# A change to a kernel

A Trainium2 kernel in raw Bass. Each change is traced through the code before it is run; then its result is given, and at the end why.

## The inputs

The reference program's inputs, by name, type and shape:

~~~text
L0_attn_hidden_states: float32 [8, 256, 256]
L0_attn_in_proj_w: float32 [4640, 256]
L0_attn_z_bias: float32 [256]
L0_attn_conv_w: float32 [4352, 4]
L0_attn_conv_b: float32 [4352]
L0_attn_D: float32 [32]
L0_attn_out_proj_w: float32 [256, 256]
L0_attn_norm1_w: float32 [256]
L0_attn_norm2_w: float32 [256]
L0_attn_gate_w: float32 [1024, 256]
L0_attn_up_w: float32 [1024, 256]
L0_attn_down_w: float32 [256, 1024]
L0_ffn_W: float32 [256, 256]
L0_ffn_gate_w: float32 [8, 256]
L0_ffn_A: float32 [8, 16, 256]
L0_ffn_B: float32 [8, 256, 16]
L1_attn_Wq: float32 [256, 256]
L1_attn_bq: float32 [256]
L1_attn_Wk: float32 [256, 256]
L1_attn_bk: float32 [256]
L1_attn_Wv: float32 [256, 256]
L1_attn_bv: float32 [256]
L1_attn_Wo: float32 [256, 256]
L1_attn_bo: float32 [256]
L1_ffn_router_w: float32 [64, 256]
L1_ffn_router_bias: float32 [64]
L1_ffn_gate_w: float32 [64, 64, 256]
L1_ffn_up_w: float32 [64, 64, 256]
L1_ffn_down_w: float32 [64, 256, 64]
L1_ffn_sh_gate_w: float32 [2, 256, 256]
L1_ffn_sh_up_w: float32 [2, 256, 256]
L1_ffn_sh_down_w: float32 [2, 256, 256]
~~~

## The kernel

This version passes the check below. Parts that the changes do not touch are left out, as marked.

~~~python
from contextlib import ExitStack
import concourse.bass as bass
from concourse import mybir
ALU = mybir.AluOpType
ACT = mybir.ActivationFunctionType
AX = mybir.AxisListType
F32 = mybir.dt.float32
BF16 = mybir.dt.bfloat16
U32 = mybir.dt.uint32
P = 128
D = 256
DC = D // P
SEQ = 256
TOKENS = 8 * SEQ
GROUP = 512
ROUNDS = TOKENS // GROUP
TILES = GROUP // P
SEQS = GROUP // SEQ
EPS = 1e-5
HEADS = 32
STATE = 64
HEADDIM = D // HEADS
TAPS = 4
# ... lines 24 to 28 left out
FF = 1024
# ... lines 30 to 34 left out
LAG = 5
E1, TOPK, F1, CAP = 64, 4, 64, 32
# ... lines 37 to 42 stand in the diff
    def __init__(self, banks, full, drained):
        self.banks, self.full_sems, self.drained_sems = banks, full, drained
        self.place, self.count, self.bank_of = {}, [0] * len(banks), {}
        self.base = [0] * len(banks)
    def use(self, key, bank, r=0):
        if (key, r) in self.place:
            raise ValueError(f"{key} has its bank already")
        self.place[key, r] = (bank, self.count[bank])
        self.bank_of[key] = bank
        self.count[bank] += 1
# ... lines 53 to 56 left out
    def before(self, key, r):
        b, n = self.place[key, r]
        return self.drained_sems[b], self.base[b] + n + 1
    def full(self, key, r):
        b, n = self.place[key, r]
        return self.full_sems[b], self.base[b] + n + 1
    def drained(self, key, r):
        b, n = self.place[key, r]
        return self.drained_sems[b], self.base[b] + n + 2
    def fills(self, key, r=None):
        return self.full_sems[self.bank_of[key] if r is None else self.place[key, r][0]]
    def drains(self, key, r=None):
        return self.drained_sems[self.bank_of[key] if r is None else self.place[key, r][0]]
class Signal:
    def __init__(self, sem, per):
        self.sem, self.per = sem, per
    def at(self, r, n):
        return r * self.per + n
def sandwich(nc, A, out):
    with ExitStack() as ctx:
        def sb(name, shape, dt=F32):
            return ctx.enter_context(nc.sbuf_tensor(name, shape, dt))
        def sem(name):
            return ctx.enter_context(nc.semaphore(name))
        consts_cast = sem("consts_cast")
        settled = sem("settled")
        def settle(eng):
            eng.sem_inc(settled, 1)
        def signal(name, per):
            return Signal(sem(name), per)
        banks = [ctx.enter_context(nc.psum_tensor(f"bank{i}", [P, 512], F32)) for i in (0, 1)]
        both_cb = [ctx.enter_context(nc.psum_tensor(f"bank{i}_{i + 1}", [P, 2, 512], F32)) for i in (2, 4, 6)]
# ... lines 89 to 95 stand in the diff
        sh_dram = nc.dram_tensor("sh_dram", (TOKENS, D), F32, kind="Internal").ap()
        ident = sb("ident", [P, P])
# ... lines 98 to 104 left out
        half = sb("half", [P, TILES])
# ... lines 106 to 116 left out
        w_lb = sb("w_lb", [P, D])
# ... lines 118 to 123 left out
        xin = sb("xin", [P, TILES, D])
        hn = sb("hn", [P, TILES, D])
# ... lines 126 to 128 left out
        h1 = sb("h1", [P, TILES, D])
        cstage = h1[:, :, :].rearrange("p (a t) d -> p a (t d)", a=2)
        x1 = sb("x1", [P, TILES, D])
        tmp = sb("tmp", [P, TILES, D])
        xf = sb("xf", [P, TILES, D])
        stats = sb("stats", [P, TILES, 6])
        mv = sb("mv", [P, TILES, 2])
        ve = sb("ve", [P, TILES])
        rs = sb("rs", [P, TILES])
# ... lines 138 to 143 left out
        sm1 = sb("sm1", [P, TILES])
        sm = sb("sm", [P, TILES])
        hf = sb("hf", [P, FF // P, GROUP])
# ... lines 147 to 169 left out
        ix = sb("ix", [P, TILES, 8], U32)
        ixf0 = sb("ixf0", [P, TILES, 2])
        ixf = sb("ixf", [P, TILES, TOPK])
# ... lines 173 to 185 stand in the diff
        oh0 = sb("oh0", [P, TILES, 2, EXPERTS0])
        wk = sb("wk", [P, TILES, TOPK])
# ... lines 188 to 208 left out
        before = sb("before", [P, TILES + 1, E1], BF16)
# ... lines 210 to 212 left out
        wts = sb("wts", [P, ROUNDS, TILES * TOPK])
# ... lines 214 to 228 left out
        plan = BankPlan(banks, full, drained)
# ... lines 230 to 315 left out
        CREDIT = 16
# ... lines 317 to 357 left out
        top_ready = signal("top_ready", 1)
        top_exp = signal("top_exp", 1)
# ... lines 360 to 366 stand in the diff
        x3_out = sem("x3_out")
        sh_out = sem("sh_out")
        zero_filled = sem("zero_filled")
# ... lines 370 to 372 left out
        EPAIRS = EGROUPS // 2
# ... lines 374 to 376 left out
        ew = pieces(w_in[:, :, :], EG * D) + pieces(x_pad[:, :, :], EG * D) + pieces(w_gu[:, :, :], EG * D) \
# ... lines 378 to 382 left out
        xg = [(xin, hn, xf, x1)[g // 4][:, g % 4, :] for g in range(EGROUPS)]
        xgT = [uT[:, i, :].rearrange("p (g k s) -> p g k s", g=2, k=DC) for i in range(2)]
        small = w_lora[:, :, :].rearrange("p k n -> p (k n)")
        esg = [small[:, i * P:(i + 1) * P].rearrange("p (g f) -> p g f", g=2) for i in range(2)]
        eh = [small[:, (2 + i) * P:(3 + i) * P] for i in range(2)]
# ... lines 388 to 400 stand in the diff
            tail.use(("XG", p), p % 2)
            tail.use(("GU", p), 2 + p % 2)
            tail.use(("HT", p), 4 + p % 2)
            for g in (2 * p, 2 * p + 1):
# ... lines 405 to 436 stand in the diff
            sp.wait_ge(x3_out, 16 * ROUNDS + CREDIT)
            sp.wait_ge(sh_out, 16 * ROUNDS + CREDIT)
# ... lines 439 to 449 stand in the diff
                    pe.wait_ge(xg_in[g], 16)
                pe.wait_ge(*tail.before(("XG", p), 0))
# ... lines 452 to 456 left out
                mm.then_inc(tail.fills(("XG", p)), 1)
            def gate_up(p):
                pe.wait_ge(*tail.drained(("XG", p), 0))
                pe.wait_ge(*tail.before(("GU", p), 0))
                pe.wait_ge(e_in[p], 64)
                for i in range(2):
                    for e in range(EG):
                        rows = slice(CAP * e, CAP * (e + 1))
# ... lines 465 to 467 left out
                mm.then_inc(tail.fills(("GU", p)), 1)
            def turn_hidden(p):
                pe.wait_ge(*tail.drained(("GU", p), 0))
                pe.wait_ge(*tail.before(("HT", p), 0))
                pe.transpose(tail[("HT", p)][:, 0:P], eh[p % 2], ident[:, :]).then_inc(tail.fills(("HT", p)), 1)
            def down(p):
                pe.wait_ge(*tail.drained(("HT", p), 0))
                for g in (2 * p, 2 * p + 1):
                    pe.wait_ge(*tail.before(("YO", g), 0))
                for e in range(EG):
                    rows = slice(CAP * e, CAP * (e + 1))
                    for i in range(2):
# ... lines 480 to 482 left out
                        if e == EG - 1:
                            mm.then_inc(tail.fills(("YO", 2 * p + i)), 1)
            turn(0)
            gate_up(0)
            for p in range(EPAIRS):
                if p + 1 < EPAIRS:
                    turn(p + 1)
                turn_hidden(p)
# ... lines 491 to 507 stand in the diff
                act.activation(xgT[p % 2].rearrange("p g k s -> p (g k s)"), tail[("XG", p)][:, :], ACT.Copy)\
                    .then_inc(tail.drains(("XG", p)), 1)
# ... lines 510 to 513 left out
            def turned_hidden(p):
                act.wait_ge(*tail.full(("HT", p), 0))
                act.activation(ehT[p % 2], tail[("HT", p)][:, 0:P], ACT.Copy).then_inc(tail.drains(("HT", p)), 1)
            turned_tokens(0)
            gate(0)
            for p in range(EPAIRS):
                if p + 1 < EPAIRS:
                    turned_tokens(p + 1)
# ... lines 522 to 547 stand in the diff
                    pool.wait_ge(x3_out, 16 * ROUNDS + CREDIT)
                pool.indirect_dma_start(
                    out=xg[g], out_offset=None, in_=xn_dram,
                    in_offset=bass.IndirectOffsetOnAxis(ap=tidx[:, g:g + 1], axis=0)).then_inc(xg_in[g], 16)
            def scatter(g):
                pool.wait_ge(*tail.drained(("YO", g), 0))
                pool.indirect_dma_start(
# ... lines 555 to 561 stand in the diff
                gather(g)
# ... lines 563 to 573 stand in the diff
                def step(ins):
# ... lines 575 to 585 stand in the diff
                dve.tensor_tensor(eh[p % 2].rearrange("p (g f) -> p g f", g=2), esg[p % 2],
                                  tail[("GU", p)][:, 0:2 * P].rearrange("p (g j) -> p g j", g=2)[:, :, F1:P],
                                  ALU.mult).then_inc(tail.drains(("GU", p)), 1)
            def results(p):
                if p >= 4:
                    dve.wait_ge(y_out[p % 4], 32 * (p // 4))
                for i in range(2):
# ... lines 593 to 635 stand in the diff
        def tok(r, n=GROUP, o=0):
            return slice(r * GROUP + o, r * GROUP + o + n)
        @block.sync
# ... lines 639 to 645 stand in the diff
                              (cstage[:, 1, 0:2 * P], "qkey_mask"),
                              (cstage[:, 0, TRI:512], "earlier"),
                              (row_parts[:, :, :], "row_parts"),
# ... lines 649 to 655 left out
            def load_weights(g):
# ... lines 657 to 663 left out
                if g == 7:
                    sp.dma_start(w_lora[:, :, :], A["w_lora"]).then_inc(w_sem["lora"], 16)
                    sp.dma_start(w_lb[:, :], A["w_lb"]).then_inc(w_sem["lora"], 16)
# ... lines 667 to 678 left out
            def broadcast_rows(r):
# ... lines 680 to 686 left out
                if r > 1:
                    sp.wait_ge(sh_out, 16 * (r - 1) + CREDIT)
                    settle(sp)
                for g in range(2 * PAIRS):
                    p, b = steps[g]
                    h = head_of(p, 0)
                    if g == 3 and r > 0:
                        store_rows(r - 1)
                        sp.wait_ge(x3_out, 16 * r + CREDIT)
# ... lines 696 to 699 left out
                    sp.dma_start(crow[g % CROWS], cum_dram[h:h + 5:4, b, :].unsqueeze(0)
                                 .broadcast_to([P, 2, TRI])).then_inc(crow_in[g % CROWS], 16)
                    if r == 0:
                        load_weights(g)
                        if g == 15:
                            sp.wait_ge(pads_zero, PADS)
                        if g >= 15 and g - 15 < TOKENS * TOPK // GROUP:
                            fill_results(g - 15)
                if r == 0:
                    sp.dma_start(xn_dram[0:1, :], xf[0:1, 0, :]).then_inc(zero_filled, 16)
# ... lines 710 to 717 stand in the diff
                             x1[:, :, :]).then_inc(x3_out, 16)
            def store_shared(r):
                for j in range(2):
                    sp.wait_ge(*plan.drained(("SD", j), r))
                    settle(sp)
# ... lines 723 to 729 stand in the diff
                sp.dma_start(xf[:, :, :], A["x"][tok(r + 1), :]
                             .rearrange("(t p) d -> p t d", p=P)).then_inc(x_ahead, 16)
            def next_x(r):
                sp.wait_ge(x_free.sem, x_free.at(r, 2))
                settle(sp)
# ... lines 735 to 802 left out
        def _(pe):
# ... lines 804 to 822 left out
            def shared_hidden(g, j, d):
                for name, o in (("SG", 2 * g * P), ("SU", SHF + 2 * g * P)):
# ... lines 825 to 832 left out
                    mm.then_inc(plan.fills(key, d), 1)
            def shared_down(j, d, tiles=(0, 1)):
                key = ("SD", j)
                if tiles[0] == 0:
                    for g in range(SHF // P // 2):
                        pe.wait_ge(*plan.drained(("SU", (g, j)), d))
                    pe.wait_ge(*plan.before(key, d))
# ... lines 840 to 844 left out
                if tiles[-1] == 1:
                    mm.then_inc(plan.fills(key, d), 1)
            def positions(d):
                pe.wait_ge(chosen_ready.sem, chosen_ready.at(d, 1))
                pe.wait_ge(*plan.before("pos", d))
                for t in range(TILES):
                    pe.matmul(plan["pos"][:, t * E1:(t + 1) * E1], earlier[:, :], chosen[:, t, :],
                              start=True, stop=False)
                    mm = pe.matmul(plan["pos"][:, t * E1:(t + 1) * E1], ones_bf[:, :], before[:, t, :],
                                   start=False, stop=True)
# ... lines 855 to 864 stand in the diff
            x_cols = [slice(D + c * P, D + (c + 1) * P) for c in range(DC)]
            dt_cols = slice(2 * D, 2 * D + HEADS)
            first_linears(pe, "mix", [("dt", w_in, dt_cols), (("X", 0), w_in, x_cols[0])], 0, -1)
            linear(pe, ("X", 1), w_in, x_cols[1], 0)
            pe.wait_ge(consts_cast, 1)
            for r in range(ROUNDS):
# ... lines 871 to 877 left out
                pe.wait_ge(*plan.before("cumT", r))
# ... lines 879 to 882 left out
                mm.then_inc(plan.fills("cumT"), 1)
# ... lines 884 to 897 left out
                def products(n):
                    p, b, e = uses[n]
                    rows = slice(e * STATE, (e + 1) * STATE)
# ... lines 901 to 906 left out
                def add_y(p, b):
                    pe.wait_ge(*plan.drained(("CB", p, b), r))
                    ns = [2 * step_of[i, b] + e for i in (p - 1, p) for e in range(2)]
                    for i in range(2):
                        for n in ns:
# ... lines 912 to 919 left out
                            else:
                                pe.matmul(y[:, o + P:o + SEQ], x_block(2 * b + 1, q, hq),
                                          s[:, SEQ:TRI], start=False, stop=True,
                                          skip_group_check=True).then_inc(y_added.sem, 1)
# ... lines 924 to 963 left out
                def project_out(c, j):
                    for i in range(2):
                        t = 2 * j + i
                        mm = pe.matmul(plan[("O", j)][:, i * D:(i + 1) * D], yg[:, c, t * P:(t + 1) * P],
                                       w_out[:, c, :], start=c == 0 and i == 0, stop=c == DC - 1,
                                       skip_group_check=True)
# ... lines 970 to 1055 left out
                def scores(n, k):
# ... lines 1057 to 1066 left out
                    if k is not None:
                        bt, ct, et, heads_t = of_pair(k)
                        ot = bt * SEQ
# ... lines 1070 to 1072 left out
                    for half_of_keys in range(2):
                        if n is not None:
                            for i, (h, rows) in enumerate(heads):
                                qh, kh = qT[e][rows, c, o:o + SEQ], kT[e][rows, c, o:o + SEQ]
                                if half_of_keys == 0:
                                    pe.matmul(S[:, i, 0:P], qh[:, 0:P], kh[:, 0:P], start=False, stop=False,
                                              skip_group_check=True)
# ... lines 1080 to 1101 left out
                def add_o(four, parts=(0, 1)):
# ... lines 1103 to 1106 left out
                    for i in parts:
                        for k in (2 * four, 2 * four + 1):
                            b, c, e, heads = of_pair(k)
                            for x, (h, rows) in enumerate(heads):
# ... lines 1111 to 1116 left out
                                else:
                                    mm = pe.matmul(o[:, P:SEQ], v, probs[:, P:SEQ], start=False, stop=True,
                                                   skip_group_check=True)
# ... lines 1120 to 1178 left out
        def _(act):
# ... lines 1180 to 1222 left out
            for r in range(ROUNDS):
                def first_tap(key, dst, j):
                    act.wait_ge(*plan.full(key, r))
                    act.activation(dst, plan[key][:, :], ACT.Identity, bias=conv_b[:, j:j + 1],
                                   scale=conv_w[:, j, TAPS - 1:TAPS]).then_inc(tap0.sem, 1)
# ... lines 1228 to 1260 left out
                def decay(g):
                    p, b = steps[g]
                    for e in range(2):
# ... lines 1264 to 1268 left out
                        act.activation(dec[:, n % 4, 0:SEQ], crow[g % CROWS][:, e, 0:SEQ], ACT.Exp,
                                       bias=cum_tok[:, 2 * b, h:h + 1], scale=-1.0)
                        act.activation(dec[:, n % 4, SEQ:TRI], crow[g % CROWS][:, e, SEQ:TRI], ACT.Exp,
                                       bias=cum_tok[:, 2 * b + 1, h:h + 1], scale=-1.0).then_inc(decayed.sem, 1)
# ... lines 1273 to 1314 left out
                def keep_queries_or_keys(name, c, j):
                    key, cols = (name, c, j), slice(j * HALF, (j + 1) * HALF)
                    act.wait_ge(*plan.full(key, r))
                    for e in range(2):
                        if name == "Q":
                            ins = act.activation(qT[e][:, c, cols], plan.of(key, r)[:, cols], ACT.Identity,
                                                 bias=qbias[:, c, e:e + 1], scale=parity[:, 6 + e:7 + e])
                        else:
                            ins = act.activation(kT[e][:, c, cols], plan.of(key, r)[:, cols], ACT.Identity,
                                                 bias=kbias[:, c, e:e + 1], scale=parity[:, 4 + e:5 + e])
# ... lines 1325 to 1362 left out
        def _(pool):
            def power(n, cols, r):
                pool.wait_ge(var_ready.sem, var_ready.at(r, n))
                pool.tensor_tensor(rs[:, cols], ve[:, cols], half[:, cols], ALU.pow).then_inc(rstd_ready.sem, 1)
            def ahead_power(r, n):
                pool.wait_ge(ahead_var.sem, ahead_var.at(r, n))
                pool.tensor_tensor(rs1[:, :], ve1[:, :], half[:, :], ALU.pow).then_inc(ahead_rstd.sem, 1)
            pool.memset(half[:, :], -0.5).then_inc(pads_zero, 1)
            pool.memset(x_pad[:, :, :], 0.0).then_inc(pads_zero, 1)
            pool.memset(before[:, :, :], 0.0).then_inc(pads_zero, 1)
            pool.memset(table[:, :, :], 0.0).then_inc(pads_zero, 1)
# ... lines 1374 to 1378 left out
            pool.memset(xf[:, :, :], 0.0).then_inc(pads_zero, 1)
            pool.memset(nmax[:, :, :, :], 0.0).then_inc(pads_zero, 1)
            pool.wait_ge(pads_zero, PADS)
# ... lines 1382 to 1394 stand in the diff
            for r in range(ROUNDS):
                for g in range(2 * PAIRS):
                    pool.wait_ge(crow_in[g % CROWS], (r * (2 * PAIRS // CROWS) + g // CROWS) * 16 + 16)
                    settle(pool)
# ... lines 1399 to 1404 left out
                    if g % 2 == 1 and 2 <= p < PAIRS - 1:
# ... lines 1406 to 1409 left out
                        pool.tensor_tensor(x, x, last_product, ALU.add).then_inc(conv_sum.sem, 1)
# ... lines 1411 to 1434 left out
        def _(dve):
# ... lines 1436 to 1488 left out
            count = [0]
            def link(ins):
                count[0] += 1
                ins.then_inc(chain, 1)
                dve.wait_ge(chain, count[0])
# ... lines 1494 to 1582 left out
            def routed_slots(d):
                dve.wait_ge(*plan.full("pos", d))
                dve.tensor_tensor(
                    prod, oh, plan["pos"][:, 0:TILES * E1].rearrange("p (t e) -> p t e", t=TILES)
                    .unsqueeze(2).broadcast_to([P, TILES, TOPK, E1]), ALU.mult).then_inc(plan.drains("pos"), 1)
# ... lines 1588 to 1597 left out
            def routed_top(d):
                link(dve.tensor_reduce(wsum_moe[:, :], lk[:, :, :], AX.X, ALU.max))
                dve.tensor_tensor(lk[:, :, :], lk[:, :, :],
                                  wsum_moe[:, :].unsqueeze(2).broadcast_to([P, TILES, TOPK]),
                                  ALU.subtract).then_inc(top_ready.sem, 1)
            def routed_places(d):
                dve.tensor_tensor(oh_place[:, :, :], place[:, :, :].rearrange("p t k -> p (t k)").unsqueeze(2)
                                  .broadcast_to([P, TILES * TOPK, P]),
                                  iota[:, :].unsqueeze(1).broadcast_to([P, TILES * TOPK, P]),
                                  ALU.is_equal).then_inc(places_ready.sem, 1)
# ... lines 1608 to 1614 stand in the diff
                dve.wait_ge(top_exp.sem, top_exp.at(d, 1))
                link(dve.tensor_reduce(wsum_moe[:, :], wk_moe[:, :, :], AX.X, ALU.add))
                link(dve.reciprocal(wsum_moe[:, :], wsum_moe[:, :]))
                dve.tensor_tensor(wts[:, d, :].rearrange("p (t k) -> p t k", t=TILES),
                                  wk_moe[:, :, :], wsum_moe[:, :].unsqueeze(2).broadcast_to([P, TILES, TOPK]), ALU.mult)
# ... lines 1620 to 1622 left out
            for r in range(ROUNDS):
                norms = [0]
                def ask(variance, cols):
                    norms[0] += 1
                    dve.tensor_scalar(ve[:, cols], variance, EPS, None, ALU.add).then_inc(var_ready.sem, 1)
# ... lines 1628 to 1670 left out
                def tiles(x, cols):
# ... lines 1672 to 1839 left out
                def keep_values(j):
# ... lines 1841 to 1845 left out
                    ins.then_inc(plan.drains(("V", j)), 1)
                def attended(j):
                    dve.wait_ge(*plan.full(("W", j), r))
                    dve.tensor_tensor(h1[:, H[j], :],
                                      plan[("W", j)][:, :].rearrange("p (t d) -> p t d", t=2),
                                      att_rows[:, 1, :].unsqueeze(1).broadcast_to([P, 2, D]),
                                      ALU.add).then_inc(plan.drains(("W", j)), 1)
# ... lines 1853 to 1859 left out
                def routed_moments(j):
                    add_shift(j)
                    moments(tiles(x1, H[j]), H[j])
                    ask(mv[:, H[j], 1], H[j])
                def routed_norm(j):
# ... lines 1865 to 1871 stand in the diff
                    dve.wait_ge(*plan.full(("S", n), r))
                    S = pair_banks(("S", n))
                    col = heads[0][1].start + 16 * (1 - e)
                    for i, cols in enumerate((slice(0, P), slice(P, TRI))):
                        ins = dve.tensor_reduce(nmax[:, n // 4 % 2, i, col:col + 33:32], S[:, :, cols], AX.X,
                                                ALU.max, negate=True)
                    ins.then_inc(plan.drains(("S", n)), 1)
                def keep_maxima(q):
# ... lines 1880 to 1885 left out
                    ins.then_inc(plan.drains(("NM", q)), 1)
                def outputs(f):
# ... lines 1888 to 1891 left out
                    if f == 0 and r > 0:
                        dve.wait_ge(sh_out, 16 * r + CREDIT)
                    flat = tmp[:, e, :]
                    dve.transpose(flat, plan[key][:, 0:SEQ]).then_inc(plan.drains(key), 1)
# ... lines 1896 to 1951 left out
def _layouts(np, i):
# ... lines 1953 to 1961 left out
    low = np.where(q >= k, 0.0, -1e30).astype(f)
    att = [i["L1_attn_" + n] for n in ("Wq", "Wk", "Wv", "Wo")]
    heads = [4 * (4 * (p // 8) + 2 * (p % 2) + e) + p % 8 // 2 for p in range(16) for e in range(2)]
    state = (np.array(heads)[:, None] * 64 + np.arange(64)).ravel()
# ... lines 1966 to 1973 stand in the diff
        "ident": np.eye(128, dtype=f),
        "iota": np.tile(np.arange(128, dtype=f), (128, 1)),
        "parity": np.stack([side * w for w, side in
                            [(1.0, s) for s in (np.arange(128) % 32 < 16, np.arange(128) % 32 >= 16)]
                            + [(1.0, np.arange(128) % 32 == n) for n in (16, 0)]
# ... lines 1979 to 1985 stand in the diff
        "conv_w": np.ascontiguousarray(i["L0_attn_conv_w"][conv_rows].reshape(34, 128, 4).transpose(1, 0, 2)),
        "conv_b": np.ascontiguousarray(i["L0_attn_conv_b"][conv_rows].reshape(34, 128).T),
# ... lines 1988 to 2018 left out
~~~

## The check

Each version is built for the chip and then run in the instruction-level simulator with its race detector on. The run must end, and the outputs must be finite and agree with the reference within bounds. A version can fail by a data race, a semaphore race, a deadlock, NaN or inf, wrong values, a read of memory that it has not written, or a refusal by the build. The simulator fills memory that was never written with NaN and refuses most reads of bytes that still belong to an earlier tile.

## Change 1, to the kernel above

~~~diff
--- before.py
+++ after.py
@@ -37,6 +37,7 @@
 SHF = 512
 SLOTS = E1 * CAP
 NOWHERE = 4 * TOKENS * TOPK
+LANES = P // TOPK
 EG = P // CAP
 EGROUPS = E1 // EG
 class BankPlan:
@@ -89,7 +90,7 @@
         banks += [pair[:, i, :] for pair in both_cb for i in range(2)]
         full = [sem(f"bank_full{i}") for i in range(8)]
         drained = [sem(f"bank_drained{i}") for i in range(8)]
-        xn_dram = nc.dram_tensor("xn_dram", (1 + TOKENS, D), F32, kind="Internal").ap()
+        xn_dram = nc.dram_tensor("xn_dram", (P + TOKENS, D), F32, kind="Internal").ap()
         y_dram = nc.dram_tensor("y_dram", (TOKENS * TOPK, D), F32, kind="Internal").ap()
         cum_dram = nc.dram_tensor("cum_dram", (HEADS, SEQS, TRI), F32, kind="Internal").ap()
         x3_dram = nc.dram_tensor("x3_dram", (TOKENS, D), F32, kind="Internal").ap()
@@ -173,13 +174,12 @@
         group_u = sb("group_u", [P, TILES, TOPK], U32)
         group_f = sb("group_f", [P, TILES, TOPK])
         place = sb("place", [P, TILES, TOPK])
-        row_parts = sb("row_parts", [P, 2, TILES * TOPK])
+        row_parts = sb("row_parts", [P, 3, TILES * TOPK])
         in_group = sb("in_group", [P, TILES * TOPK, EGROUPS])
-        oh_rows = sb("oh_rows", [P, TILES * TOPK, 2, EGROUPS], BF16)
+        oh_rows = sb("oh_rows", [P, TILES * TOPK, 3, EGROUPS], BF16)
         oh_place = yg[:, :, :].rearrange("p c n -> p (c n)").bitcast(BF16).rearrange("p (i q) -> p i q", q=P)
-        table = sb("table", [P, 2, EGROUPS])
+        table = sb("table", [P, 3, EGROUPS])
         row_f = sb("row_f", [P, EGROUPS])
-        row_u = sb("row_u", [P, EGROUPS], U32)
         empty = sb("empty", [P, EGROUPS])
         tidx = sb("tidx", [P, EGROUPS], U32)
         yidx = sb("yidx", [P, EGROUPS], U32)
@@ -360,7 +360,7 @@
         chosen_ready = signal("chosen_ready", 1)
         groups_ready = signal("groups_ready", 1)
         places_ready = signal("places_ready", 1)
-        rows_ready = signal("rows_ready", 2)
+        rows_ready = signal("rows_ready", 3)
         row_chain = signal("row_chain", 1)
         table_chain = sem("table_chain")
         xn_out = sem("xn_out")
@@ -388,13 +388,17 @@
         ehT = [small[:, (4 + i) * P:(5 + i) * P] for i in range(2)]
         yt = [u[:, 2 * i:2 * i + 2, :] for i in range(2)] \
             + [uT_moe[:, i, :].rearrange("p (g d) -> p g d", g=2) for i in range(2)]
-        yk = [hf[:, 2 * s:2 * s + 2, :].rearrange("p a b -> p (a b)").rearrange("p (k d) -> p k d", k=TOPK)
-              for s in range(TILES)]
+        yk = [ew[i].rearrange("p (b d) -> p b d", b=TOPK) for i in range(TOKENS // P)]
+        assert len(yk) <= 3 * (EPAIRS - 2)
         shx = [piece.rearrange("p (a d) -> p a d", a=2)
                for home in (dec[:, :, :], turned_p[:, :, :], xc[:, :, :], sz[:, :, :], yg[:, :, :], w_sgu[:, :, :])
                for piece in pieces(home, 2 * D)]
-        acc = [xin[:, s, :] for s in range(4)]
-        ot = [tmp[:, s, :] for s in range(4)]
+        ot = [tmp[:, s, :] for s in range(4)] + [xin[:, s, :] for s in range(4)]
+        bases = [hn[:, s, :] for s in range(4)]
+        lane_mask, lane_block = w_lb[:, 0:LANES], w_lb[:, LANES:LANES + TOPK]
+        spread = hf[:, 0:4, :].rearrange("p f n -> p (f n)").rearrange("p (t k j) -> p t k j", k=TOPK, j=LANES)
+        stat = [home.rearrange("p a b -> p (a b)").rearrange("p (t b j) -> p t b j", b=TOPK, j=LANES)
+                for home in (h1[:, :, :], hf[:, 6:8, :])]
         tail = BankPlan(banks, full, drained)
         tail.base = plan.count
         for p in range(EPAIRS):
@@ -405,32 +409,38 @@
                 tail.use(("YO", g), 6 + g % 2)
         sums = BankPlan(banks, full, drained)
         sums.base = [n + m for n, m in zip(tail.base, tail.count)]
-        for i in range(TOKENS // P):
-            sums.use(("SUM", i), i % 4)
+        sums.use("lanes", 4)
+        sum_sets = [(2 * q, 2 * q + 1) for q in range(TOKENS // P // 2 - 1)] + [(i,) for i in (TOKENS // P - 2, TOKENS // P - 1)]
+        for q in range(len(sum_sets) - 1):
+            sums.use(("SUM", q), (0, 1, 2, 3, 6, 7, 5, 4)[q])
+        sum_of = {i: sums[("SUM", i // 2)][:, i % 2 * D:(i % 2 + 1) * D] for i in range(TOKENS // P)}
         e_in = [sem(f"e_in{p}") for p in range(EPAIRS)]
         xg_in = [sem(f"xg_in{g}") for g in range(EGROUPS)]
         e_silu = signal("e_silu", EPAIRS)
         y_out = [sem(f"y_out{s}") for s in range(4)]
         tidx_ready = sem("tidx_ready")
         yidx_ready = sem("yidx_ready")
-        yk_in = [sem(f"yk_in{s}") for s in range(TILES)]
+        yk_in = [sem(f"yk_in{i}") for i in range(TOKENS // P)]
         shx_in = [sem(f"shx_in{q}") for q in range(TOKENS // P // 4)]
-        var2 = signal("var2", TOKENS // P)
-        rstd2 = signal("rstd2", TOKENS // P)
-        out_ready = signal("out_ready", TOKENS // P)
-        stored = [sem(f"stored{s}") for s in range(4)]
-        chain2 = signal("dve_chain2", 3 * TOKENS // P)
-        diag = [h1[:, 2 * i:2 * i + 2, :].rearrange("p t (k q) -> p (t k) q", q=P) for i in range(2)]
-        diag_ready = sem("diag_ready")
+        sum_done = sem("sum_done")
+        spread_ready = sem("spread_ready")
+        stat_ready = sem("stat_ready")
+        var2 = sem("var2")
+        rstd2 = sem("rstd2")
+        shift2 = sem("shift2")
+        based = sem("based")
+        out_ready = sem("out_ready")
+        stored = [sem(f"stored{s}") for s in range(len(ot))]
+        chain2 = sem("dve_chain2")
         def load_experts(sp, p):
             for g in (2 * p, 2 * p + 1):
                 sp.dma_start(egu[g], A["w_egu"][:, :, g * EG:(g + 1) * EG, :]).then_inc(e_in[p], 16)
                 rows = slice(g % 2 * F1, g % 2 * F1 + F1)
                 sp.dma_start(edn[p][rows, :, :], A["w_edn"][:, g * EG:(g + 1) * EG, :]).then_inc(e_in[p], 16)
-        def load_results(eng, s, i):
-            eng.dma_start(yk[s].rearrange("p k d -> p (k d)"),
-                          y_dram[i * P * TOPK:(i + 1) * P * TOPK, :].rearrange("(p k) d -> p (k d)", k=TOPK))\
-                              .then_inc(yk_in[s], 16)
+        def load_results(eng, i):
+            eng.dma_start(yk[i].rearrange("p b d -> p (b d)"),
+                          y_dram[i * P * TOPK:(i + 1) * P * TOPK, :].rearrange("(p b) d -> p (b d)", b=TOPK))\
+                              .then_inc(yk_in[i], 16)
         def tail_sync(sp):
             sp.wait_ge(tidx_ready, 1)
             sp.wait_ge(top_ready.sem, top_ready.at(LAST, 1))
@@ -439,11 +449,16 @@
             for i in range(TOKENS // P):
                 for n, sums_dram in enumerate((sh_dram, x3_dram)):
                     sp.dma_start(shx[i][:, n, :], sums_dram[i * P:(i + 1) * P, :]).then_inc(shx_in[i // 4], 16)
+            for s in range(4):
+                sp.wait_ge(y_out[s], 16 * EGROUPS // 4)
+            for i in range(1, TOKENS // P, 2):
+                load_results(sp, i)
             for i in range(TOKENS // P):
-                sp.wait_ge(out_ready.sem, i + 1)
-                sp.dma_start(out[i * P:(i + 1) * P, :], ot[i % 4]).then_inc(stored[i % 4], 16)
-            for s in range(4):
-                sp.wait_ge(stored[s], 16 * (TOKENS // P // 4) + CREDIT)
+                s = i % len(ot)
+                sp.wait_ge(out_ready, i + 1)
+                sp.dma_start(out[i * P:(i + 1) * P, :], ot[s]).then_inc(stored[s], 16)
+            for s in range(len(ot)):
+                sp.wait_ge(stored[s], 16 * (TOKENS // P // len(ot)))
         def tail_tensor(pe):
             def turn(p):
                 for g in (2 * p, 2 * p + 1):
@@ -491,17 +506,28 @@
                 if p + 1 < EPAIRS:
                     gate_up(p + 1)
                 down(p)
-            for i in range(TOKENS // P):
-                s = i % TILES
-                pe.wait_ge(*sums.before(("SUM", i), 0))
-                settle(pe)
-                pe.wait_ge(yk_in[s], 16 * (i // TILES + 1))
-                settle(pe)
-                pe.wait_ge(diag_ready, i + 1)
-                for k in range(TOPK):
-                    mm = pe.matmul(sums[("SUM", i)][:, 0:D], diag[i % 2][:, k, :], yk[s][:, k, :],
-                                   start=k == 0, stop=k == TOPK - 1)
-                mm.then_inc(sums.fills(("SUM", i)), 1)
+            pe.wait_ge(spread_ready, 1)
+            pe.wait_ge(*sums.before("lanes", 0))
+            for t in range(TOKENS // P):
+                mm = pe.matmul(sums["lanes"][:, t * TOPK:(t + 1) * TOPK],
+                               spread[:, t, :, :].rearrange("p k j -> p (k j)"), lane_block, start=True, stop=True)
+            mm.then_inc(sums.fills("lanes"), 1)
+            for q, tiles in enumerate(sum_sets):
+                if q < len(sum_sets) - 1:
+                    pe.wait_ge(*sums.before(("SUM", q), 0))
+                for i in tiles:
+                    acc = sum_of[i]
+                    if i % 4 == 0:
+                        pe.wait_ge(shx_in[i // 4], 128)
+                    pe.matmul(acc, ident[:, :], shx[i][:, 0, :], start=i % 2 == 0, stop=False, skip_group_check=True)
+                    pe.wait_ge(yk_in[i], 16)
+                    if i % (TOKENS // P // 2) == 0:
+                        pe.wait_ge(stat_ready, 1 + i // (TOKENS // P // 2))
+                    for b in range(TOPK):
+                        rows = slice(LANES * b, LANES * (b + 1))
+                        mm = pe.matmul(acc[rows, :], stat[i // 8][:, i % 8, b, :], yk[i][:, b, :],
+                                       start=False, stop=i % 2 == 1, skip_group_check=True)
+                mm.then_inc(sum_done, 1)
         def tail_scalar(act):
             def turned_tokens(p):
                 act.wait_ge(*tail.full(("XG", p), 0))
@@ -522,26 +548,17 @@
                 turned_hidden(p)
                 if p + 1 < EPAIRS:
                     gate(p + 1)
-            def diagonals(i):
-                if i >= 2:
-                    act.wait_ge(*sums.full(("SUM", i - 2), 0))
-                for k in range(TOPK):
-                    w = wts[:, i // TILES, i % TILES * TOPK + k:i % TILES * TOPK + k + 1]
-                    ins = act.activation(diag[i % 2][:, k, :], ident[:, :], ACT.Copy, scale=w)
-                ins.then_inc(diag_ready, 1)
-            diagonals(0)
-            diagonals(1)
             for s in range(4):
                 act.wait_ge(y_out[s], 16 * EGROUPS // 4)
-            for s in range(TILES):
-                load_results(act, s, s)
-            for i in range(TOKENS // P):
-                if i + 2 < TOKENS // P:
-                    diagonals(i + 2)
-                else:
-                    act.wait_ge(*sums.full(("SUM", i), 0))
-                if i + TILES < TOKENS // P:
-                    load_results(act, i % TILES, i + TILES)
+            for i in range(0, TOKENS // P, 2):
+                load_results(act, i)
+            for q, tiles in enumerate(sum_sets):
+                act.wait_ge(shift2, q + 1)
+                for i in tiles:
+                    if i >= len(bases):
+                        act.wait_ge(out_ready, i - len(bases) + 1)
+                    act.activation(bases[i % len(bases)], shx[i][:, 1, :], ACT.Identity,
+                                   bias=sm[:, i % TILES:i % TILES + 1]).then_inc(based, 1)
         def tail_pool(pool):
             def gather(g):
                 if g == 12:
@@ -555,7 +572,7 @@
                     out=y_dram, out_offset=bass.IndirectOffsetOnAxis(ap=yidx[:, g:g + 1], axis=0),
                     in_=yt[g // 2 % 4][:, g % 2, :], in_offset=None, bounds_check=TOKENS * TOPK - 1,
                     oob_is_err=False).then_inc(y_out[g // 2 % 4], 16)
-            pool.wait_ge(xn_out, 16 * ROUNDS + CREDIT)
+            pool.wait_ge(xn_out, 16 * TOPK * ROUNDS + CREDIT)
             pool.wait_ge(zero_filled, ZERO_FILL)
             pool.wait_ge(tidx_ready, 1)
             for g in range(EGROUPS):
@@ -563,11 +580,14 @@
             pool.wait_ge(yidx_ready, 1)
             for g in range(EGROUPS):
                 scatter(g)
-            for i in range(TOKENS // P):
-                s = i % TILES
-                pool.wait_ge(var2.sem, i + 1)
-                pool.tensor_tensor(rs[:, s:s + 1], ve[:, s:s + 1], half[:, 0:1], ALU.pow)\
-                    .then_inc(rstd2.sem, 1)
+            for q, tiles in enumerate(sum_sets):
+                cols = slice(tiles[0] % TILES, tiles[-1] % TILES + 1)
+                pool.wait_ge(var2, q + 1)
+                pool.tensor_tensor(rs[:, cols], ve[:, cols], half[:, cols], ALU.pow).then_inc(rstd2, 1)
+                pool.wait_ge(rstd2, q + 1)
+                if tiles[0] >= TILES:
+                    pool.wait_ge(based, tiles[-1] - TILES + 1)
+                pool.tensor_tensor(sm[:, cols], sm1[:, cols], rs[:, cols], ALU.mult).then_inc(shift2, 1)
         def tail_vector(dve, shared_gate, routed_chosen_logits, routed_top, routed_weights):
             def result_rows():
                 steps = [0]
@@ -575,11 +595,13 @@
                     steps[0] += 1
                     ins.then_inc(table_chain, 1)
                     dve.wait_ge(table_chain, steps[0])
-                step(dve.scalar_tensor_tensor(row_f[:, :], table[:, 0, :], 64.0, table[:, 1, :], ALU.mult, ALU.add))
-                step(dve.tensor_copy(row_u[:, :], row_f[:, :]))
-                dve.tensor_scalar(tidx[:, :], row_u[:, :], 2, None, ALU.logical_shift_right).then_inc(tidx_ready, 1)
-                step(dve.tensor_scalar(empty[:, :], row_f[:, :], 0.0, float(NOWHERE), ALU.is_equal, ALU.mult))
-                dve.scalar_tensor_tensor(yidx[:, :], row_f[:, :], -float(TOPK), empty[:, :], ALU.add, ALU.add)\
+                dve.scalar_tensor_tensor(tidx[:, :], table[:, 0, :], float(P), table[:, 1, :], ALU.mult, ALU.add)\
+                    .then_inc(tidx_ready, 1)
+                step(dve.scalar_tensor_tensor(row_f[:, :], table[:, 0, :], float(P * TOPK), table[:, 1, :],
+                                              ALU.mult, ALU.add))
+                step(dve.tensor_scalar(empty[:, :], table[:, 0, :], 0.0, float(NOWHERE), ALU.is_equal, ALU.mult))
+                step(dve.scalar_tensor_tensor(row_f[:, :], table[:, 2, :], float(P), row_f[:, :], ALU.mult, ALU.add))
+                dve.scalar_tensor_tensor(yidx[:, :], row_f[:, :], -float(P * TOPK), empty[:, :], ALU.add, ALU.add)\
                     .then_inc(yidx_ready, 1)
             def gate(p):
                 dve.wait_ge(e_silu.sem, e_silu.at(0, p + 1))
@@ -593,43 +615,60 @@
                     key = ("YO", 2 * p + i)
                     dve.wait_ge(*tail.full(key, 0))
                     dve.tensor_copy(yt[p % 4][:, i, :], tail[key][:, 0:D]).then_inc(tail.drains(key), 1)
+            count = [0]
+            def link2(ins):
+                count[0] += 1
+                ins.then_inc(chain2, 1)
+                dve.wait_ge(chain2, count[0])
             result_rows()
             for g in range(2):
                 shared_gate(g, 1, g, LAST)
             routed_chosen_logits(LAST)
             routed_top(LAST)
             routed_weights(LAST)
+            link2(dve.tensor_reduce(lane_mask, ident[:, :].rearrange("p (a j) -> p j a", j=LANES), AX.X, ALU.add))
+            link2(dve.tensor_reduce(lane_block, ident[:, :].rearrange("p (b j) -> p b j", j=LANES), AX.X, ALU.add))
             gate(0)
             for p in range(EPAIRS):
                 if p + 1 < EPAIRS:
                     gate(p + 1)
                 results(p)
-            count = [0]
-            def link(ins):
-                count[0] += 1
-                ins.then_inc(chain2.sem, 1)
-                dve.wait_ge(chain2.sem, count[0])
-            def finish(i):
-                s = i % TILES
-                dve.wait_ge(rstd2.sem, i + 1)
-                dve.wait_ge(stored[i % 4], CREDIT + 16 * (i // 4))
-                a = acc[s]
-                link(dve.tensor_scalar(a, a, mv[:, s, 0:1], rs[:, s:s + 1], ALU.subtract, ALU.mult))
-                dve.tensor_tensor(ot[i % 4], shx[i][:, 1, :], a, ALU.add).then_inc(out_ready.sem, 1)
-            for i in range(TOKENS // P):
-                s = i % TILES
-                dve.wait_ge(shx_in[i // 4], 128)
-                dve.wait_ge(*sums.full(("SUM", i), 0))
-                dve.tensor_tensor(acc[s], sums[("SUM", i)][:, 0:D], shx[i][:, 0, :], ALU.add)\
-                    .then_inc(sums.drains(("SUM", i)), 1)
-                dve.wait_ge(*sums.drained(("SUM", i), 0))
-                link(dve.bn_stats(stats[:, s, :], acc[s]))
-                settle(dve)
-                link(dve.bn_aggr(mv[:, s, :], stats[:, s, :]))
-                dve.tensor_scalar(ve[:, s:s + 1], mv[:, s, 1:2], EPS, None, ALU.add).then_inc(var2.sem, 1)
-                if i >= 1:
-                    finish(i - 1)
-            finish(TOKENS // P - 1)
+                if p == 3:
+                    dve.tensor_tensor(spread, wts[:, :, :].rearrange("p r (t k) -> p (r t) k", k=TOPK).unsqueeze(3)
+                                      .broadcast_to([P, TOKENS // P, TOPK, LANES]),
+                                      lane_mask.unsqueeze(1).unsqueeze(1)
+                                      .broadcast_to([P, TOKENS // P, TOPK, LANES]), ALU.mult).then_inc(spread_ready, 1)
+            dve.wait_ge(*sums.full("lanes", 0))
+            for h in range(2):
+                n = TOKENS // P // 2
+                dve.tensor_tensor(stat[h], sums["lanes"][:, h * n * TOPK:(h + 1) * n * TOPK]
+                                  .rearrange("p (t b) -> p t b", b=TOPK).unsqueeze(3).broadcast_to([P, n, TOPK, LANES]),
+                                  lane_mask.unsqueeze(1).unsqueeze(1).broadcast_to([P, n, TOPK, LANES]),
+                                  ALU.mult).then_inc(stat_ready, 1)
+            def finish(q):
+                tiles = sum_sets[q]
+                dve.wait_ge(rstd2, q + 1)
+                for i in tiles:
+                    s = i % len(ot)
+                    if i >= len(ot):
+                        dve.wait_ge(stored[s], 16 * (i // len(ot)))
+                    dve.wait_ge(based, i + 1)
+                    dve.scalar_tensor_tensor(ot[s], sum_of[i], rs[:, i % TILES:i % TILES + 1],
+                                             bases[i % len(bases)], ALU.mult, ALU.add).then_inc(out_ready, 1)
+            for q, tiles in enumerate(sum_sets):
+                cols = slice(tiles[0] % TILES, tiles[-1] % TILES + 1)
+                dve.wait_ge(sum_done, q + 1)
+                for i in tiles:
+                    ins = dve.bn_stats(stats[:, i % TILES, :], sum_of[i])
+                link2(ins)
+                for i in tiles:
+                    ins = dve.bn_aggr(mv[:, i % TILES, :], stats[:, i % TILES, :])
+                link2(ins)
+                dve.tensor_scalar(sm1[:, cols], mv[:, cols, 0], -1.0, None, ALU.mult)
+                dve.tensor_scalar(ve[:, cols], mv[:, cols, 1], EPS, None, ALU.add).then_inc(var2, 1)
+                if q >= 1:
+                    finish(q - 1)
+            finish(len(sum_sets) - 1)
         def head_of(p, e):
             return 4 * (4 * (p // 8) + 2 * (p % 2) + e) + p % 8 // 2
         block = ctx.enter_context(nc.Block())
@@ -639,7 +678,7 @@
         def _(sp):
             for b in drained:
                 sp.sem_inc(b, 1)
-            for free in (x3_out, sh_out, xn_out, *stored):
+            for free in (x3_out, sh_out, xn_out):
                 sp.sem_inc(free, CREDIT)
             sp.dma_start(xin[:, :, :], A["x"][0:GROUP, :].rearrange("(t p) d -> p t d", p=P)).then_inc(x_in, 16)
             for dst, name in ((ident[:, :], "ident"), (iota[:, :], "iota"), (parity[:, :], "parity"),
@@ -710,8 +749,9 @@
             def store_rows(r):
                 sp.wait_ge(u_ready.sem, u_ready.at(r, 8))
                 settle(sp)
-                sp.dma_start(xn_dram[tok(r, GROUP, 1), :].rearrange("(t p) d -> p t d", p=P),
-                             xf[:, :, :]).then_inc(xn_out, 16)
+                lanes = xn_dram[tok(r, GROUP, P), :].rearrange("(t j b) d -> b j t d", j=LANES, b=TOPK)
+                for b in range(TOPK):
+                    sp.dma_start(lanes[b], xf[LANES * b:LANES * (b + 1), :, :]).then_inc(xn_out, 16)
                 sp.wait_ge(x3_ready.sem, x3_ready.at(r, 2))
                 settle(sp)
                 sp.dma_start(x3_dram[tok(r), :].rearrange("(t p) d -> p t d", p=P),
@@ -723,7 +763,7 @@
                 sp.dma_start(sh_dram[tok(r), :].rearrange("(t p) d -> p t d", p=P),
                              tmp[:, :, :]).then_inc(sh_out, 16)
             def ahead_x(r):
-                sp.wait_ge(xn_out, 16 * r + CREDIT)
+                sp.wait_ge(xn_out, 16 * TOPK * r + CREDIT)
                 settle(sp)
                 sp.wait_ge(zero_filled, ZERO_FILL)
                 settle(sp)
@@ -855,10 +895,10 @@
                 mm.then_inc(plan.fills("pos"), 1)
             def add_to_table(d):
                 pe.wait_ge(*plan.before("table", d))
-                pe.wait_ge(rows_ready.sem, rows_ready.at(d, 2))
+                pe.wait_ge(rows_ready.sem, rows_ready.at(d, 3))
                 pe.wait_ge(places_ready.sem, places_ready.at(d, 1))
                 for i in range(TILES * TOPK):
-                    mm = pe.matmul(plan["table"][:, 0:2 * EGROUPS], oh_place[:, i, :],
+                    mm = pe.matmul(plan["table"][:, 0:3 * EGROUPS], oh_place[:, i, :],
                                    oh_rows[:, i, :, :].rearrange("p h g -> p (h g)"), start=i == 0,
                                    stop=i == TILES * TOPK - 1)
                 mm.then_inc(plan.fills("table"), 1)
@@ -1382,13 +1422,13 @@
             def spread_rows(d):
                 pool.wait_ge(groups_ready.sem, groups_ready.at(d, 1))
                 settle(pool)
-                for h in range(2):
+                for h in range(3):
                     pool.tensor_tensor(oh_rows[:, :, h, :], in_group[:, :, :], row_parts[:, h, :].unsqueeze(2)
                                        .broadcast_to([P, TILES * TOPK, EGROUPS]), ALU.mult)\
                                            .then_inc(rows_ready.sem, 1)
-                pool.wait_ge(rows_ready.sem, rows_ready.at(d, 2))
+                pool.wait_ge(rows_ready.sem, rows_ready.at(d, 3))
                 settle(pool)
-                pool.tensor_scalar(row_parts[:, 0, :], row_parts[:, 0, :], float(GROUP * TOPK // 64), None, ALU.add)\
+                pool.tensor_scalar(row_parts[:, 0, :], row_parts[:, 0, :], float(TILES), None, ALU.add)\
                     .then_inc(row_chain.sem, 1)
                 pool.wait_ge(row_chain.sem, row_chain.at(d, 1))
                 settle(pool)
@@ -1608,7 +1648,7 @@
             def add_rows(d):
                 dve.wait_ge(*plan.full("table", d))
                 dve.tensor_tensor(table[:, :, :], table[:, :, :],
-                                  plan["table"][:, 0:2 * EGROUPS].rearrange("p (h g) -> p h g", h=2),
+                                  plan["table"][:, 0:3 * EGROUPS].rearrange("p (h g) -> p h g", h=3),
                                   ALU.add).then_inc(plan.drains("table"), 1)
                 dve.wait_ge(*plan.drained("table", d))
             def routed_weights(d):
@@ -1865,7 +1905,7 @@
                     answered()
                     if j == 0:
                         dve.wait_ge(zero_filled, ZERO_FILL)
-                        dve.wait_ge(xn_out, r * 16 + CREDIT)
+                        dve.wait_ge(xn_out, r * 16 * TOPK + CREDIT)
                     normed(tiles(x1, H[j]), xf, H[j]).then_inc(u_ready.sem, 1)
                 def maxima(n):
                     b, c, e, heads = of_pair(n)
@@ -1966,8 +2006,11 @@
     conv_rows = np.concatenate([np.arange(256), 256 + state, 2304 + state])
     pairs = 512 + state.reshape(16, 1, 128) + 2048 * np.arange(2)[None, :, None]
     proj_rows = np.concatenate([np.arange(512), np.arange(4608, 4640), pairs.ravel()])
-    rows = (4 * (128 * np.arange(4)[None, :, None] + np.arange(128)[:, None, None])
-            + np.arange(4)[None, None, :] + 4).reshape(128, 16)
+    lane = np.arange(128)
+    rows = np.zeros((128, 3, 4, 4), f)
+    rows[:, 0] = 1 + np.arange(4)[:, None]
+    rows[:, 1] = (4 * (lane % 32) + lane // 32)[:, None, None]
+    rows[:, 2] = np.arange(4)
     gu = np.concatenate([i["L1_ffn_gate_w"], i["L1_ffn_up_w"]], 1)
     a = {
         "x": np.ascontiguousarray(i["L0_attn_hidden_states"].reshape(-1, 256)),
@@ -1979,7 +2022,7 @@
                             + [(1.0, np.arange(128) % 32 != n) for n in (16, 0)]
                             + [(0.25, s) for s in (np.arange(128) % 32 < 16, np.arange(128) % 32 >= 16)]], 1).astype(f),
         "qkey_mask": np.concatenate([low.T, low.T], 1),
-        "row_parts": np.stack([rows // 64, rows % 64], 1).astype(f),
+        "row_parts": rows.reshape(128, 3, 16),
         "earlier": (k < q).astype(f),
         "chan": channels(i["L0_attn_z_bias"], np.repeat(i["L0_attn_D"], 8), i["L0_attn_norm1_w"],
                          i["L0_attn_norm2_w"], i["L1_attn_bq"], i["L1_attn_bk"]),
~~~

### Trace

1. Hunks in order.
- LANES = 128/4 = 32.
- `xn_dram` grows from 1+2048 to 128+2048 rows.
- `row_parts`, `oh_rows` and `table` go from 2 to 3 parts; `row_u` goes.
- `rows_ready` counts 3 per round.
- `yk` moves from `hf` to `ew`. `ot` becomes tmp plus xin, `bases` is hn, the lane masks sit in `w_lb`, `spread` and `stat` sit in `hf` and `h1`.
- `sums` gains "lanes" on bank 4 and SUM keys over banks 0,1,2,3,6,7,5,4.
- New semaphores: `sum_done`, `spread_ready`, `stat_ready`, `shift2`, `based`. `stored` loses its credit.
- The SP, PE, ACT, Pool and DVE tails are rewritten. `xn_out` gets 64 per round. The host layout of `row_parts` changes.

2. Row arithmetic. Lane p = 32b+j is stored at row 4j+b of its tile, by `"(t j b) d -> b j t d"` from offset P. The host gives `4 * (lane % 32) + lane // 32`, which equals 4j+b. Part 0 is 1+t, plus 4 per round through `float(TILES)`, so tidx = 128(1+T)+4j+b, which is the stored row. The last is 128·16+127 = 2175, inside 2176 rows. An empty slot gives row 0, which `xn_dram[0:1, :]` fills with zeros. One-hot values reach 127 and part 0 in `oh_rows` reaches 16, all exact in BF16. Agreement holds.

3. Result rows. yidx = 512(1+T)+128k+4j+b−512 = 512T+128k+4j+b. `load_results` puts row 4p'+b at partition p' and block b, hence p' = 32k+j. An empty slot adds NOWHERE = 32768, giving 32256, above the bound 8191, and is skipped. This closes.

4. Weights. `lane_mask` is 1 where p%32 = j, and `lane_block` is 1 where p//32 = b. The "lanes" product at partition (k,j) and column b is then the weight of token 32b+j for choice k. `stat` spreads it over j, and each matmul writes 32 partitions at 0, 32, 64 or 96. `spread` needs 16·4·32 = 2048 columns and hf[0:4] has 2048; each `stat` needs 8·4·32 = 1024 columns and h1 and hf[6:8] have 1024. The values are right.

5. Chains. `xn_out`: four DMAs give 64 per round, and all three waits use 16·TOPK. `rows_ready`: three increments, and both waits ask for 3. `stored` has no credit and waits for 16 only from i = 8; the end waits for 32 from two stores per slot. These counts match.

6. Is `yk` overwritten too early? Loads wait for all of `y_out` at 64 per slot, which follows every scatter, and so every "down" that reads the weights in `ew`. Closed by `wait_ge(y_out[s], 16 * EGROUPS // 4)`.

7. Do `sm1`, `sm` and `bases` collide on reuse? For q = 2, tiles (4,5), DVE writes sm1 columns 0:2 after finish(0), which waited for `based`, itself after Pool's `shift2`. Pool waits for based ≥ 2 before rewriting sm. ACT waits for out_ready ≥ 1 before bases[0] is reused. For q = 8, tile 15, Pool waits for based ≥ 12 and ACT for out_ready ≥ 12. All of these close.

8. The sums plan, by hand. TOKENS//P = 16, so `sum_sets` is (0,1),(2,3),...,(12,13),(14,),(15,): nine sets. Keys ("SUM", 0..7) are registered. The first use on bank 4 is "lanes", place (4, 0). SUM 7 is `(0, 1, 2, 3, 6, 7, 5, 4)[7]` = 4, place (4, 1). The others are each the first use of their bank.

9. What does bank 4's drained semaphore reach? It starts at 1 from `sp.sem_inc(b, 1)`. Call B = sums.base[4], the plan uses plus the tail uses HT 0, 2, 4, 6. Each use drains once, as `turned_hidden` shows for HT, which gives 1+B. `before("lanes")` asks for B+0+1, so PE passes and fills "lanes".

10. Who drains "lanes"? The DVE waits `sums.full("lanes", 0)` and reads the bank in two `tensor_tensor` instructions, each ending `.then_inc(stat_ready, 1)`. Nothing names `sums.drains("lanes")`. The old `sums.drains(("SUM", i))` increment was removed, and no new line increments any sums drain. For q = 0..6 this does no harm: each asks for base+1 on a bank whose tail uses have drained. Banks 0 to 3 get this from XG and GU, bank 5 from HT and banks 6 and 7 from YO.

11. The PE loop. q = 0: bank 0 passes, tiles 0 and 1 run, `sum_done` = 1. q = 4, tiles 8 and 9: bank 6 passes and `stat_ready` ≥ 2 is met. q = 6, tiles 12 and 13: bank 5 passes, `sum_done` = 7. q = 7: the guard `q < len(sum_sets) - 1` is 7 < 8, so PE executes `pe.wait_ge(*sums.before(("SUM", 7), 0))`, that is drained[4] ≥ B+1+1 = B+2. The semaphore holds B+1.

12. Could another increment lift it? `stat_ready` is a separate semaphore, and it does prove the reads of "lanes" finished, but the wait names drained[4]. All plan and tail drains are already spent in B. The body of `plan.use` over the rounds is left out; the passing kernel's `before` and `drained` waits rest on one drain per use. DVE then stops at sum_done ≥ 8, Pool at var2 ≥ 8, ACT at shift2 ≥ 8 and SP at out_ready ≥ 13. None of them can increment drained[4].

13. Remaining place: tile 15 shares bank 4 with tile 14, and PE would write it after `sum_done` 8 while DVE's `bn_stats` reads tile 14. The Trainium skill's PSUM page says two engines on one bank and quadrant collide even at disjoint columns. PE never reaches these matmuls, since they lie behind the stopped wait.

14. Ranking. The missing drain of "lanes" stops PE on every schedule before tile 14. The possible bank conflict at tile 15 lies behind it. The earlier address and count checks closed. The forecast is a hang with outputs 14 and 15 never produced.

Verdict before the run: it deadlocks (chance of passing: 4 in 100).

### Result

The version deadlocked.

~~~text
DeadlockException: Deadlock detected!
simulate(): machine quiescent with 45 timeline(s) still parked — deadlock:
  core 0 I-13322: parked on SemWait { wait: SyncWait { sync_type: semaphore, id: 228, ant_name: Some("sum_done"), wait_mode: sem_ge_imm, wait_value: Some(8), wait_reg: None }, receive_overhead_ns: 7 }
  core 0 I-5853: parked on SemWait { wait: SyncWait { sync_type: semaphore, id: 114, ant_name: Some("bank_drained4"), wait_mode: sem_ge_imm, wait_value: Some(163), wait_reg: None }, receive_overhead_ns: 29 }
[cut]
~~~

## Trying a fix

Steps 10 and 11 found it: `bank_drained4` is parked at 163, so B is 161 and the missing increment is the drain of "lanes"; `sum_done` 8 is tile 14. DVE must post it after both reads. Step 13's bank conflict, thereby exposed, needs `var2` 8 before tile 15.

~~~diff
--- before.py
+++ after.py
@@ -516,4 +516,6 @@
                 if q < len(sum_sets) - 1:
                     pe.wait_ge(*sums.before(("SUM", q), 0))
+                else:
+                    pe.wait_ge(var2, q)
                 for i in tiles:
                     acc = sum_of[i]
@@ -646,4 +648,6 @@
                                   lane_mask.unsqueeze(1).unsqueeze(1).broadcast_to([P, n, TOPK, LANES]),
                                   ALU.mult).then_inc(stat_ready, 1)
+            dve.wait_ge(stat_ready, 2)
+            dve.sem_inc(sums.drains("lanes"), 1)
             def finish(q):
                 tiles = sum_sets[q]
~~~

The drain follows both reads and lifts `bank_drained4` to 163, so PE reaches tile 14. The wait for `var2` 8 follows `bn_stats` of tile 14 and needs only `sum_done` 8, so it closes no cycle; `finish(7)` reads the bank after `sum_done` 9. The remaining risk is that tile 14 is read while its matmuls carry `stop=False`, or that a fault in the rewritten tail was hidden. Neither outweighs the closed count. Chance of passing: 80 in 100.

The patched version passed the check.

The run bears out the missing drain: with `dve.sem_inc` added, the tail ends and the outputs agree; it did not run on a chip. The patch cures the fault. The `var2` wait was not tested alone, so its need is not proven by the run; it rests on the bank rule of step 13. That wait needs more than `sum_done` 8: in DVE's program order `var2` 8 also lies behind `finish(0)` to `finish(5)` and their waits on `rstd2`, `based` and `stored`. None of these needs tile 15, so the wait still closes no cycle.

## Why change 1 failed

A counted drain plan needs one drain for each registered use that another use of the same bank follows, because `before` asks for `self.base[b] + n + 1`. The rule comes from that arithmetic; `stat_ready` orders the reads but does not count there. Before the change, the `acc[s]` sum that read each SUM bank also posted `sums.drains(("SUM", i))`, and neighbouring tiles had different banks. The same semaphore wait would hang a chip too (not run).

The trace in hindsight. The forecast was right, and steps 9 to 11 decided it. One statement falls short: step 14's "outputs 14 and 15 never produced" leaves out 12 and 13. `finish(6)` comes after the `sum_done` 8 wait, so only 12 results are signalled, as step 12's `out_ready` ≥ 13 already implies. Step 12 rested on left-out drains in the rounds; the parked wait and the passing run fit its assumption. Step 6 relied on a mostly left-out layout of `ew`. The bank conflict in step 13 was real in the code but not reached. The patched version keeps tiles 14 and 15 in bank 4 and holds PE until `var2` is 8, which comes after `bn_stats` of tile 14 and also after its `bn_aggr` and the write of `ve`.

To carry over. When a bank gains an extra registered use in a counted fill-and-drain plan, check that each use with a later use on that bank is followed, after its last read, by an increment of that bank's drain semaphore. A separate ready signal orders the reads but does not satisfy the next use's `before` wait.
